# A change to a kernel

A Trainium2 kernel in raw Bass. Each change is traced through the code before it is run; then its result is given, and at the end why.

## The inputs

From the reference program:

~~~python
kernel_name = 'mk_perceiver_d1_seqx_r4_9545d5'
~~~

The reference program's inputs, by name, type and shape:

~~~text
x: float32 [2, 256, 256]
ctx_512: float32 [2, 4096, 128]
L0_xattn_Wq: float32 [256, 256]
L0_xattn_bq: float32 [256]
L0_xattn_Wk: float32 [128, 256]
L0_xattn_bk: float32 [256]
L0_xattn_Wv: float32 [128, 256]
L0_xattn_bv: float32 [256]
L0_xattn_Wo: float32 [256, 256]
L0_xattn_bo: float32 [256]
L0_attn_Wqkv_w: float32 [768, 256]
L0_attn_Wqkv_b: float32 [768]
L0_attn_proj: float32 [24, 16]
L0_attn_out_w: float32 [256, 256]
L0_attn_out_b: float32 [256]
L0_ffn_qw: float32 [256, 256]
L0_ffn_qb: float32 [256]
L0_ffn_kw: float32 [256, 64]
L0_ffn_kb: float32 [64]
L0_ffn_vw: float32 [256, 64]
L0_ffn_vb: float32 [64]
L0_ffn_ow: float32 [256, 256]
L0_ffn_ob: float32 [256]
L0_ffn_gate_w: float32 [256, 8]
L0_ffn_w1: float32 [8, 256, 512]
L0_ffn_w2: float32 [8, 512, 256]
L0_ffn_norm1_w: float32 [256]
L0_ffn_norm2_w: float32 [256]
~~~

## The kernel

This version passes the check below. Parts that the changes do not touch are left out, as marked.

~~~python
from contextlib import ExitStack
import concourse.bass as bass
from concourse import mybir
F32 = mybir.dt.float32
F32R = mybir.dt.float32r
BF16 = mybir.dt.bfloat16
F16 = mybir.dt.float16
ALU = mybir.AluOpType
ACT = mybir.ActivationFunctionType
AX = mybir.AxisListType
P = 128
B, L, D = 2, 256, 256
H, DH = 16, 16
NK, DC = 4096, 128
RT = B * L // P
KT = D // P
GH = 4
NG = B * H // GH
M = 24
E, FF, CAP = 8, 512, 160
TPB = NK // P
VW = DH + 1
# ... lines 23 to 66 left out
def build(nc, t_in, out):
    with ExitStack() as ctx:
        place = {}
        free = [-(-nc.sbuf_base // 64) * 64]
        def sb(name, shape, dt=F32, over=None, off=0):
            n = 2 if dt in (BF16, F16) else 4
            for x in shape[1:]:
                n *= x
            if over is None:
                at = free[0]
                free[0] += -(-n // 32) * 32
            else:
                at = place[over] + off
            place[name] = at
            return nc.alloc_sbuf_tensor_at(name, shape, dt, offset=at)
        def sem(name):
            return ctx.enter_context(nc.semaphore(name))
        ps = ctx.enter_context(nc.psum_tensor("ps", [P, 8, 512], F32))
        identf = sb("identf", [P, P])
        identb = sb("identb", [P, P], BF16)
        onesf = sb("onesf", [P, P])
        X = sb("X", [P, RT, D])
        lnx = sb("lnx", [P, RT, D])
        lnT = sb("lnT", [P, KT, B * L])
# ... lines 91 to 102 left out
        big = sb("big", [P, 2, GH, NK], BF16)
# ... lines 104 to 110 left out
        Vg = sb("Vg", [P, 2, TPB * GH * VW + 32 - VW])
# ... lines 112 to 172 left out
        def link_dve(ins):
            count["dve"] += 1
            ins.then_inc(s_dve_own, 1)
            nc.vector.wait_ge(s_dve_own, count["dve"])
# ... lines 177 to 180 left out
        def link_pool(ins):
            count["pool"] += 1
            ins.then_inc(s_pool_own, 1)
            nc.gpsimd.wait_ge(s_pool_own, count["pool"])
        xin = t_in["x"].rearrange("b (r p) d -> p (b r) d", p=P)
        cin = t_in["ctx_512"].rearrange("b (p t) c -> p b t c", p=P)
        def view(tensor_words, at, shape, dt=F32):
            n = 1
            for x in shape[1:]:
                n *= x
            words = n if dt == F32 else n // 2
            v = tensor_words[:, at:at + words]
            if dt != F32:
                v = v.bitcast(dt)
            if len(shape) == 2:
                return v
            names = "abcd"[:len(shape) - 1]
            return v.rearrange(f"p ({' '.join(names)}) -> p {' '.join(names)}",
                               **{c: x for c, x in zip(names, shape[1:])})
        bigw = big.rearrange("p a j n -> p (a j n)").bitcast(F32)
        ctxw = ctxT.rearrange("p b n -> p (b n)")
        kw_ = kpt.rearrange("p a n -> p (a n)")
        vgw = Vg.rearrange("p g n -> p (g n)")
        ptw = PT.rearrange("p a n -> p (a n)")
        QN = view(bigw, 0, [P, RT, H, P], BF16)
        KN = view(bigw, 4096, [P, RT, H, P], BF16)
        FQ = view(bigw, 8192, [P, RT, H, P], BF16)
        FK = view(bigw, 12288, [P, RT, H, P], BF16)
        wqkvT = view(ctxw, 512, [P, KT, 3 * D])
        projb = view(ctxw, 0, [P, 8 * M])
        w1 = view(ctxw, 0, [P, E, KT, FF])
        w2 = view(bigw, 8192, [P, E, FF // P, D])
        QK = view(kw_, 0, [P, RT, 2 * D])
        fq = view(kw_, 2048, [P, RT, H, M])
        fk = view(kw_, 3584, [P, RT, H, M])
        FKL = view(kw_, 5120, [P, RT, H, M], BF16)
        PG = view(kw_, 0, [P, 2, GH * L])
        As = view(kw_, 2048, [P, RT, H, VW])
        Gs = view(kw_, 3136, [P, RT, H, VW])
        xT = view(vgw, 0, [P, 2, KT, B * L])
        xsq = view(vgw, 2048, [P, RT, 2 * D])
        KSg = view(vgw, 0, [P, 2, 2 * GH * P], BF16)
# ... lines 223 to 229 stand in the diff
        woT2 = view(ptw, 2048, [P, KT, D])
        OTg = view(ptw, 2560, [P, L])
        wn1 = view(ptw, 1024, [P, D])
        wn2 = view(ptw, 1280, [P, D])
        gate = view(ptw, 1536, [P, KT, E])
        lowb = view(ptw, 1600, [P, 2, P], BF16)
        maskq = view(krw, 0, [P, 2, L], F16)
        maskk = view(krw, 256, [P, 2, L], F16)
        wmask = view(krw, 512, [P, 2, L])
        small = Qg.rearrange("p a r n -> p (a r n)")
        identh = sb("identh", [P, P], F16)
        biases = sb("biases", [P, 6 * D + 128])
        s_w2_in = sem("s_w2_in")
        s_proj_in = sem("s_proj_in")
        s_w3_in = sem("s_w3_in")
        s_experts_in = sem("s_experts_in")
        s_wT = sem("s_wT")
# ... lines 247 to 283 left out
        def slot_rows(j, n):
            return slice(64 * (j // 2) + DH * n, 64 * (j // 2) + DH * n + DH)
        def load_slots(sp, g, half):
# ... lines 287 to 289 left out
            elif g == 1 and half == 0:
                sp.wait_ge(s_spare_read, READ_NO["C", 7] + 1)
            ks = slice(2048 * half, 2048 * half + 2048)
            for j in range(GH):
                r = 64 * (g % 2) + DH * j
                for n, part in enumerate(KSL):
                    sp.dma_start(stack[slot_rows(j, n), g % 2, j % 2, ks].bitcast(F32),
                                 kparts[part][r:r + DH, ks]).then_inc(s_slots[g % 2][half], 16)
        def wait_loaded(eng, g, half):
            eng.wait_ge(s_slots[g % 2][half], SPI * (g // 2 + 1))
        def group_rows(pool, g):
# ... lines 301 to 304 left out
            for q in range(2):
# ... lines 306 to 311 left out
                ins = pool.tensor_tensor(slot(1), src, slot(0), ALU.subtract)
# ... lines 313 to 318 left out
        with nc.Block() as block:
            @block.sync
            def _(sp):
# ... lines 322 to 324 left out
                sp.dma_start(X[:, :, :], xin).then_inc(s_x_in, 16)
# ... lines 326 to 334 left out
                for t in range(2):
                    rows = stack[64 * t + SR:64 * t + MR, 0, :, :].bitcast(F32).rearrange("p j (c n) -> p (j c) n", n=512)
                    sp.dma_start(rows[:, 1:16, :],
                                 rows[:, 0:1, :].broadcast_to([MR - SR, 15, 512])).then_inc(s_ones_even, 16)
                for part, made in (("h", s_k_high), ("l", s_k_parts)):
                    sp.wait_ge(made, 4)
                    for j in range(GH):
                        for n in range(len(KSL)):
                            if KSL[n] == part:
                                sp.dma_start(stack[slot_rows(j, n), 0, j % 2, 0:2048].bitcast(F32),
                                             kparts[part][DH * j:DH * j + DH, 0:2048]).then_inc(s_slots[0][0], 16)
            @block.gpsimd
            def _(pool):
                pool.memset(onesf[:, :], 1.0).then_inc(s_const, 1)
                link_pool(pool.memset(identf[:, :], 0.0))
                link_pool(pool.affine_select(out=identf[:, :], in_=identf[:, :], compare_op=ALU.not_equal, fill=1.0,
                                             base=0, pattern=[[-1, P]], channel_multiplier=1))
                pool.tensor_copy(identb[:, :], identf[:, :]).then_inc(s_const, 1)
# ... lines 353 to 356 left out
            def _(act):
# ... lines 358 to 364 left out
                for k in range(KT):
                    act.wait_ge(s_rowsT, k + 1)
                    act.activation(lnT[:, k, :], LB[k], ACT.Copy).then_inc(s_rowsT_read, 1)
                act.wait_ge(s_wk_in, 32)
                for c in range(NCT + 1):
# ... lines 370 to 373 left out
                    if 3 <= c < 3 + RT:
                        act.wait_ge(s_q_made, c - 2)
                        act.activation(qf[:, c - 3, :], QB[(c - 3) % 2], ACT.Copy).then_inc(s_q_read, 1)
            @block.vector
            def _(dve):
# ... lines 379 to 381 left out
                dve.memset(Vg[:, :, :], 1.0).then_inc(s_ones_seed, 1)
                dve.wait_ge(s_x_in, 16)
                row_stats(dve, X)
                dve.tensor_scalar(ve[:, :], mv[:, :, 1], 1e-5, None, ALU.add).then_inc(s_var, 1)
                dve.wait_ge(s_std, 1)
                link_dve(dve.reciprocal(rs[:, :], sd[:, :]))
                for R in range(RT):
                    dve.tensor_scalar(lnx[:, R, :], X[:, R, :], mv[:, R, 0:1], rs[:, R:R + 1],
                                      ALU.subtract, ALU.mult).then_inc(s_rows_normed, 1)
                for c in range(NCT + 1):
# ... lines 392 to 394 left out
                    if c >= 1:
                        dve.wait_ge(s_k_high, c)
                        sl = slice(512 * c - 512, 512 * c)
                        dve.scalar_tensor_tensor(out=kl[:, sl], in0=KB[(c - 1) % 2], scalar=bkc[:, 0:1],
                                                 in1=kh[:, sl], op0=ALU.add,
                                                 op1=ALU.subtract).then_inc(s_k_parts, 1)
            @block.tensor
            def _(pe):
# ... lines 403 to 409 left out
                for c in range(NCT + 1):
# ... lines 411 to 424 left out
                    if 2 <= c < 2 + RT:
                        R = c - 2
                        if R == 0:
                            pe.wait_ge(s_wq_in, 32)
                            pe.wait_ge(s_rowsT_read, KT)
# ... lines 430 to 434 left out
        with nc.Block() as block:
            @block.sync
            def _(sp):
                load_slots(sp, 0, 1)
                sp.wait_ge(s_spare_read, READ_NO["C", 7] + 1)
# ... lines 440 to 467 left out
            def _(pool):
                for k in range(K0, KEND):
                    for kind, i in aux_of(k):
                        if kind == "K":
# ... lines 472 to 478 left out
                            pool.tensor_tensor(kl[:, sl], kr[:, i % 2, :], kh[:, sl], ALU.subtract).then_inc(s_k_parts, 1)
# ... lines 480 to 488 left out
                link_pool(pool.affine_select(out=maskq[:, :, :], in_=maskq[:, :, :], compare_op=ALU.is_ge,
                                             fill=-40000.0, base=0, pattern=[[P, 2], [-1, L]], channel_multiplier=1))
                link_pool(pool.affine_select(out=maskk[:, :, :], in_=maskk[:, :, :], compare_op=ALU.is_ge,
                                             fill=-40000.0, base=0, pattern=[[-P, 2], [1, L]], channel_multiplier=-1))
                link_pool(pool.affine_select(out=wmask[:, :, :], in_=wmask[:, :, :], compare_op=ALU.is_ge,
                                             fill=0.0, base=0, pattern=[[-P, 2], [1, L]], channel_multiplier=-1))
                link_pool(pool.affine_select(out=maskq[:, :, :], in_=maskq[:, :, :], compare_op=ALU.is_ge,
                                             fill=-40000.0, base=128, pattern=[[-P, 2], [1, L]],
                                             channel_multiplier=-1))
                link_pool(pool.affine_select(out=maskk[:, :, :], in_=maskk[:, :, :], compare_op=ALU.is_ge,
                                             fill=-40000.0, base=128, pattern=[[P, 2], [-1, L]],
                                             channel_multiplier=1))
# ... lines 501 to 514 left out
            def _(act):
                for k in range(K0, KEND + 3):
                    for s in (2 * k, 2 * k + 1):
                        if 0 <= s < SPG * NG:
# ... lines 519 to 521 left out
                            act.activation(PTs[s % 4], ST[s % 2], ACT.Exp, scale=SCALE).then_inc(s_probs, 1)
                    if k >= PPG and k % PPG == 0:
# ... lines 524 to 527 left out
                        act.activation(OTs[:, :], ACC[:, 0:L], ACT.Copy).then_inc(s_sums_read, 1)
                    for kind, i in aux_of(k):
                        if kind == "C":
                            act.wait_ge(s_spare_full, AUX_NO[kind, i] + 1)
                            act.activation(ctxT[:, 1, 512 * i:512 * i + 512], aux_bank(kind, i), ACT.Copy).then_inc(s_spare_read, 1)
# ... lines 533 to 538 left out
                        if kind in ("QS", "QT"):
                            act.wait_ge(s_spare_full, AUX_NO[kind, i] + 1)
                            act.activation((QSx if kind == "QS" else QTx)[:, i % 2].rearrange("p a n -> p (a n)"),
                                           aux_bank(kind, i), ACT.Copy).then_inc(s_spare_read, 1)
# ... lines 543 to 554 left out
            def _(dve):
                for k in range(K0, KEND + 3):
                    for n in units_of(k):
# ... lines 558 to 567 left out
                        if u == UPG - 1:
# ... lines 569 to 573 left out
                            dve.tensor_tensor(q[:, :, :, SR + 1], nm_, q[:, :, :, SR], ALU.subtract).then_inc(s_max_parts, 1)
                    for kind, i in aux_of(k):
                        a = AUX_NO[kind, i]
                        if kind == "OT":
# ... lines 578 to 582 left out
                            for q in range(2):
                                ins = dve.tensor_tensor(dst[:, q], o[:, q, :, 0:DH],
# ... lines 585 to 721 left out
        RH = [slice(0, 2), slice(2, 4)]
# ... lines 723 to 755 left out
        def residual_dve(dve, n, r, rows):
            for R in (2 * r, 2 * r + 1):
                dve.wait_ge(s_projected, RT * n + R + 1)
                ins = dve.tensor_tensor(rows[:, R, :], rows[:, R, :], PB[R], ALU.add)
            link_dve(ins)
        def slots_of(T, R, nh, first, step=1, w=DH):
            t = T[:, R, 0:nh, 0:P // w * w].rearrange("p h (s d) -> p h s d", d=w)
            return t[:, :, first:first + step + 1:step, :] if step > 1 else t[:, :, first, :]
        def both(x, nh, w=DH):
# ... lines 765 to 773 left out
        def lower_dve(dve, R, nk, n):
            q_ = QK[:, R, 0:D].rearrange("p (h d) -> p h d", d=DH)
            k_ = QK[:, R, D:D + DH * nk].rearrange("p (h d) -> p h d", d=DH)
            rest = att[:, 2 * (R % 2):2 * (R % 2) + 2, :].rearrange("p a n -> p (a n)")
# ... lines 778 to 824 left out
        with nc.Block() as block:
# ... lines 826 to 858 left out
            def _(dve):
# ... lines 860 to 907 left out
                for b in range(B):
                    ins = dve.tensor_tensor(ksub[:, 2 * b:2 * b + 2], sqs[:, 2 * b:2 * b + 2, 1],
                                            kls[:, b, :].unsqueeze(1).broadcast_to([P, 2, H]), ALU.add)
                link_dve(ins)
                for R in range(RT):
                    ins = dve.tensor_tensor(fk[:, R], logs(0, R), ksub[:, R, :].unsqueeze(2).broadcast_to([P, H, M]),
# ... lines 914 to 978 left out
        base = {n: 0 for n in ts}
        def attention(masked):
# ... lines 981 to 1027 left out
            with nc.Block() as block:
# ... lines 1029 to 1045 left out
                def _(pe):
# ... lines 1047 to 1125 left out
                    def sums(g, k, part):
# ... lines 1127 to 1130 left out
                        if k == 0 and g >= 1:
                            pe.wait_ge(*after("a_accg" if part else "a_acc", g))
# ... lines 1133 to 1140 left out
                        mm.then_inc(ts["a_pg" if part else "a_pv"], 1)
# ... lines 1142 to 1207 left out
                def copy_T(eng, kind, g):
# ... lines 1209 to 1213 left out
                    if uses[n][2] == "act":
                        eng.activation(o, i_, ACT.Copy).then_inc(ts["a_td_act"], 1)
# ... lines 1216 to 1218 left out
                def _(act):
                    def exps(g, k):
# ... lines 1221 to 1223 left out
                        act.activation(PTn[:, k, :], ps[:, 4:6, :], ACT.Exp, scale=SCALE).then_inc(ts["a_exp"], 1)
                    def sums_out(g):
# ... lines 1226 to 1228 left out
                        act.activation(OTs[:, :], ps[:, 6, 0:L], ACT.Copy).then_inc(ts["a_acc"], 1)
# ... lines 1230 to 1234 left out
                    for i in range(NG + 2):
# ... lines 1236 to 1239 left out
                        if masked and o >= 0:
# ... lines 1241 to 1243 left out
                            act.activation(OTg[:, :], ps[:, 7, 0:L], ACT.Copy).then_inc(ts["a_accg"], 1)
# ... lines 1245 to 1248 left out
                        if masked and i < NG:
                            if i >= 2:
                                act.wait_ge(*after("a_s", sg_no["G", i - 2, 1, 1] + 1))
# ... lines 1252 to 1266 left out
                def _(dve):
                    def bank_of(u):
                        return ps[:, SGB[sg_no[u] % len(SGB)], :].rearrange("p (j n) -> p j n", n=L)
                    def maxima(g, q, a):
# ... lines 1271 to 1274 left out
                        dve.tensor_reduce(nmall[:, 2 * b + q, at:at + 2], bank_of(u),
                                          AX.X, ALU.max, negate=True).then_inc(ts["a_sr"], 1)
                    def masked_features(g, k, a):
# ... lines 1278 to 1283 left out
                        dve.tensor_tensor(PG[:, k, 2 * L * a:2 * L * a + 2 * L].rearrange("p (j n) -> p j n", n=L)[:, :, r:L],
                                          bank_of(u)[:, :, r:L],
                                          wmask[:, k, r:L].unsqueeze(1).broadcast_to([P, 2, L - r]),
                                          ALU.mult).then_inc(ts["a_gm"], 1)
                        dve.wait_ge(*after("a_gm", n + 1))
                        dve.sem_inc(ts["a_sr"], 1)
# ... lines 1290 to 1300 left out
                    for i in range(NG + 2):
# ... lines 1302 to 1316 left out
                        if i < NG:
# ... lines 1318 to 1325 left out
                            dve.tensor_tensor(q_[:, :, :, SROWS + 2], nrs, q_[:, :, :, SROWS + 1],
                                              ALU.subtract).then_inc(ts["a_mp"], 1)
# ... lines 1328 to 1363 left out
        with nc.Block() as block:
            @block.vector
            def _(dve):
                link_dve(dve.tensor_scalar(t1, Y, 1e-24, None, ALU.max))
                for R in range(RT):
                    ins = dve.tensor_tensor(t2[:, R, :], qls[:, R, :], kls[:, R // 2, :], ALU.add)
                link_dve(ins)
                dve.sem_inc(s5["c_ln1"], 1)
# ... lines 1372 to 1378 left out
                dve.sem_inc(s5["c_ln1"], 1)
                a_ = [att[:, t, :].rearrange("p r (h d) -> p (r h) d", d=DH) for t in RH]
                link_dve(dve.reciprocal(t3, A16))
                for r in range(2):
                    ins = dve.tensor_tensor(a_[r], heads(As, r), by_head(t3, r), ALU.mult)
# ... lines 1384 to 1388 left out
                for r in range(2):
                    link_dve(dve.tensor_tensor(heads(Gs, r), heads(Gs, r), by_head(t0, r), ALU.mult))
                    dve.tensor_tensor(a_[r], a_[r], heads(Gs, r), ALU.add).then_inc(s_heads_out, 1)
                for r in range(2):
                    residual_dve(dve, 1, r, X)
                    ln_dve(dve, 2, r)
                for R in range(RT + 1):
                    if R < RT:
                        dve.wait_ge(s5["c_v"], R + 1)
                        dve.tensor_tensor(QK[:, R, 0:D + 64], ps[:, R, 0:D + 64], b_qkv3[:, 0:D + 64], ALU.add)\
                           .then_inc(s_qk_read, 1)
                        v_ = V2[:, R, 0:GH * VW].rearrange("p (h d) -> p h d", d=VW)
                        dve.tensor_tensor(v_[:, :, 0:DH], ps[:, R, D + 64:D + 128].rearrange("p (h d) -> p h d", d=DH),
                                          b_qkv3[:, D + 64:D + 128].rearrange("p (h d) -> p h d", d=DH), ALU.add)
# ... lines 1403 to 1421 left out
            def _(pool):
                pool.wait_ge(s_rowsT, 5 * KT)
                pool.wait_ge(s_rows_normed, 3 * RT)
                pool.tensor_tensor(lnx[:, :, :], lnx[:, :, :], b_o3.unsqueeze(1).broadcast_to([P, RT, D]), ALU.add)
# ... lines 1426 to 1428 left out
            def _(pe):
                for r in range(2):
                    pe.wait_ge(s_heads_out, r + 1)
                    rows_T_pe(pe, att, r)
                for R in range(RT):
                    if R % 2 == 0:
                        pe.wait_ge(s_rowsT_read, 6 + R // 2 + 1)
                    project_pe(pe, woT2, R)
                pe.wait_ge(s_w3_in, 128)
                kv = wk.rearrange("p (k n) -> p k n", k=KT)
                for R in range(RT):
                    if R % 2 == 0:
                        r = R // 2
                        pe.wait_ge(s_rows_normed, 2 * RT + 2 * r + 2)
                        rows_T_pe(pe, lnx, r)
                        pe.wait_ge(s_rowsT_read, 8 + r + 1)
                    for lo, hi, w in ((0, D, wq), (D, D + 128, kv)):
                        for k in range(KT):
                            mm = pe.matmul(ps[:, R, lo:hi], lnT[:, k, P * R:P * R + P], w[:, k, :],
# ... lines 1448 to 1455 stand in the diff
            return small[:, at:at + RT]
# ... lines 1457 to 1462 stand in the diff
            t = RH[r]
            half_stats(dve, rows, r)
            link_dve(dve.tensor_tensor(ve[:, t], mv[:, t, 0], mv[:, t, 0], ALU.mult))
            dve.scalar_tensor_tensor(out=ve[:, t], in0=ve[:, t], scalar=1e-6, in1=mv[:, t, 1],
                                     op0=ALU.add, op1=ALU.add).then_inc(s_var, 1)
            dve.wait_ge(s_std, 2 * n + r)
            link_dve(dve.reciprocal(rs[:, t], sd[:, t]))
            for R in (2 * r, 2 * r + 1):
                ins = dve.scalar_tensor_tensor(out=rows[:, R, :], in0=rows[:, R, :], scalar=rs[:, R:R + 1],
                                               in1=wn[:, :], op0=ALU.mult, op1=ALU.mult)
            link_dve(ins)
        with nc.Block() as block:
            @block.sync
            def _(sp):
                sp.dma_start(wn1[:, :], t_in["L0_ffn_norm1_w"].partition_broadcast(P)).then_inc(s7["m_wn"], 16)
                sp.dma_start(wn2[:, :], t_in["L0_ffn_norm2_w"].partition_broadcast(P)).then_inc(s7["m_wn"], 16)
                sp.dma_start(gate[:, :, :], t_in["L0_ffn_gate_w"].rearrange("(k p) e -> p k e", p=P)).then_inc(s7["m_wn"], 16)
                for b, r in enumerate(RH):
                    sp.wait_ge(s7["m_ln"], 3 + b)
                    sp.dma_start(out[b].rearrange("(r p) d -> p r d", p=P), X[:, r, :]).then_inc(s_out_stored, 16)
                sp.wait_ge(s_out_stored, 32)
            @block.gpsimd
            def _(pool):
                link_pool(pool.memset(lowb[:, :, :], 1.0))
                link_pool(pool.affine_select(out=lowb[:, 0, :], in_=lowb[:, 0, :], compare_op=ALU.is_gt, fill=0.0,
# ... lines 1488 to 1494 stand in the diff
                for r in range(2):
                    dve.tensor_tensor(att[:, RH[r], :].rearrange("p r (h d) -> p (r h) d", d=DH), heads(As, r),
                                      by_head(t1, r), ALU.mult).then_inc(s_heads_out, 1)
                dve.wait_ge(s7["m_wn"], 48)
                for r in range(2):
                    residual_dve(dve, 2, r, lnx)
                    rms_dve(dve, 3, r, lnx, wn1)
                    dve.sem_inc(s7["m_ln"], 1)
                dve.wait_ge(s7["m_sg"], 1)
                dve.wait_ge(s7["m_c"], 1)
                for first, (top, Mx) in enumerate(((top1, Ma), (top2, Mb))):
                    link_dve(dve.tensor_reduce(top, pr, AX.X, ALU.max))
                    link_dve(dve.tensor_tensor(tmp, pr, bc(top), ALU.is_equal))
                    link_dve(dve.tensor_tensor(tmp, tmp, ec, ALU.mult))
                    link_dve(dve.tensor_reduce(cm, tmp, AX.X, ALU.max))
# ... lines 1510 to 1544 stand in the diff
                rows_T_act(act, 5, 1)
# ... lines 1546 to 1560 stand in the diff
            def _(pe):
                for r in range(2):
                    pe.wait_ge(s_heads_out, 2 + r + 1)
                    rows_T_pe(pe, att, r)
                for R in range(RT):
                    if R % 2 == 0:
                        pe.wait_ge(s_rowsT_read, 10 + R // 2 + 1)
                    project_pe(pe, wo, R)
                for r in range(2):
                    pe.wait_ge(s7["m_ln"], r + 1)
                    rows_T_pe(pe, lnx, r)
                pe.wait_ge(s_rowsT_read, 7 * KT)
                for R in range(RT):
                    for k in range(KT):
# ... lines 1575 to 1613 stand in the diff
        'L0_ffn_ob', 'L0_ffn_gate_w', 'L0_ffn_w1', 'L0_ffn_w2', 'L0_ffn_norm1_w', 'L0_ffn_norm2_w']
def kernel(**inputs):
    import numpy as _np
    import concourse.bacc as _bacc
    from concourse import mybir as _mybir
    from concourse.bass_utils import run_bass_kernel_spmd as _run
    nc = _bacc.Bacc("TRN2", target_bir_lowering=False, num_devices=1)
    arrays, aps = {}, {}
    for name in _INS:
        a = _np.ascontiguousarray(inputs[name])
        arrays[f"in_{name}_dram"] = a
        aps[name] = nc.dram_tensor(f"in_{name}_dram", a.shape, _mybir.dt.from_np(a.dtype), kind="ExternalInput").ap()
    out = nc.dram_tensor("out_0_dram", (B, L, D), F32, kind="ExternalOutput").ap()
    build(nc, aps, out)
    r = _run(nc, [arrays], core_ids=[0])
    return r.results[0]["out_0_dram"]
~~~

## The check

Each version is built for the chip and then run in the instruction-level simulator with its race detector on. The run must end, and the outputs must be finite and agree with the reference within bounds. A version can fail by a data race, a semaphore race, a deadlock, NaN or inf, wrong values, a read of memory that it has not written, or a refusal by the build. The simulator fills memory that was never written with NaN and refuses most reads of bytes that still belong to an earlier tile.

## Change 1, to the kernel above

~~~diff
--- before.py
+++ after.py
@@ -223,7 +223,6 @@
         FQT = view(vgw, 1024, [P, 2, 2 * GH * P], BF16)
         FKT = view(vgw, 2048, [P, 2, 2 * GH * P], BF16)
         FKLT = view(vgw, 3072, [P, 2, 2 * GH * P], BF16)
-        hT = view(kw_, 0, [P, 2, FF // P, B * L])
         acc = view(ptw, 0, [P, RT, D])
         krw = kr.rearrange("p a n -> p (a n)")
         wraw = view(kw_, 2048, [P, 8, D])
@@ -1448,8 +1447,10 @@
                                            start=(k == 0), stop=(k == KT - 1))
                     mm.then_inc(s5["c_v"], 1)
         attention(False)
-        s7 = {n: sem(n) for n in ("m_wn", "m_ln", "m_lg", "m_sg", "m_M", "m_rk", "m_h", "m_g", "m_y",
-                                  "m_acc", "m_c")}
+        s7 = {n: sem(n) for n in ("m_wn", "m_ln", "m_lg", "m_sg", "m_M", "m_rk", "m_rows_high", "m_rows_low",
+                                  "m_weights", "m_rank1", "m_rankT", "m_rankT_read", "m_onehot", "m_gathered",
+                                  "m_slots", "m_slotsT", "m_slotsT_read", "m_ranks_all", "m_turned", "m_h", "m_g",
+                                  "m_y", "m_y_high", "m_y_low", "m_out", "m_c", "m_c_index")}
         def c8(at):
             return small[:, at:at + RT * E].rearrange("p (r e) -> p r e", e=E)
         def c1(at):
@@ -1457,6 +1458,28 @@
         pr, Ma, Mb, wt, ec, tmp = c8(0), c8(32), c8(64), c8(96), c8(128), c8(160)
         Mbf = small[:, 192:208].bitcast(BF16).rearrange("p (r e) -> p r e", e=E)
         top1, top2, rcp, cm = c1(224), c1(228), c1(232), c1(236)
+        rank1 = c8(256)
+        NT = E + 2
+        GW = D + E
+        G = sb("G", [P, 4, RT, P], F32R, over="big")
+        C = sb("C", [P, NT, B * L], F32R, over="big", off=4 * 2048)
+        yx = sb("yx", [P, 2, 2, D], F32R, over="big", off=4 * 7168)
+        lx = sb("lx", [P, 2, RT, GW], F32R, over="Vg")
+        hT = view(kw_, 0, [P, E, FF // P, CAP])
+        sT = view(kw_, 5120, [P, E, KT, CAP])
+        xg = view(vgw, 2112, [P, 2, GW])
+        slot1 = view(vgw, 2640, [P, CAP])
+        pick = view(vgw, 2800, [P, NT, P], BF16)
+        rankT = view(vgw, 3440, [P, B * L], BF16)
+        ws = view(vgw, 3696, [P, NT])
+        index1 = view(vgw, 3708, [P, 2])
+        FIRST = (8, 0, 1, 2, 3, 9, 4, 5, 6, 7)
+        AFTER = (0, 1, 2, 3, 8, 4, 5, 6, 7, 9)
+        DOWNS = ((), (0,), (1,), (2,), (3, 4), (5,), (6,), (7,), (8, 9))
+        SUMS = ((), (), (0,), (1,), (2,), (3, 4), (5,), (6,), (7, 8, 9))
+        TURNS_AT = tuple((e,) if e < 6 else (2 * e - 6, 2 * e - 5) for e in range(E))
+        UP = [ps[:, 0, 0:2 * CAP], ps[:, 1, 0:2 * CAP]]
+        GB_, CB_, TB_, YB_ = ps[:, 2, 0:GW], ps[:, 3, :], ps[:, 4, 0:2 * P], ps[:, 5, :]
         def bc(x):
             return x.unsqueeze(2).broadcast_to([P, RT, E])
         def rms_dve(dve, n, r, rows, wn):
@@ -1488,7 +1511,23 @@
                                              base=0, pattern=[[1, P]], channel_multiplier=-1))
                 link_pool(pool.iota(ec[:, :, :], pattern=[[0, RT], [-1, E]], base=E, channel_multiplier=0,
                                     allow_small_or_imprecise_dtypes=True))
+                link_pool(pool.iota(slot1, pattern=[[1, CAP]], base=1, channel_multiplier=0,
+                                    allow_small_or_imprecise_dtypes=True))
+                link_pool(pool.iota(index1[:, 0:1], pattern=[[0, 1]], base=1, channel_multiplier=1,
+                                    allow_small_or_imprecise_dtypes=True))
                 pool.sem_inc(s7["m_c"], 1)
+                link_pool(pool.memset(pick[0:E], 0.0))
+                link_pool(pool.affine_select(out=pick[0:E, 0:E, :], in_=pick[0:E, 0:E, :], compare_op=ALU.not_equal,
+                                             fill=1.0, base=0, pattern=[[-1, E], [0, P]], channel_multiplier=1))
+                rest = pick[0:E, E:NT, :].rearrange("p t (j n) -> p (t j) n", n=CAP - P)
+                link_pool(pool.affine_select(out=rest, in_=rest, compare_op=ALU.not_equal,
+                                             fill=1.0, base=0, pattern=[[-1, E], [0, CAP - P]], channel_multiplier=1))
+                pool.sem_inc(s7["m_c"], 1)
+                for r in range(2):
+                    pool.wait_ge(s7["m_rows_high"], r + 1)
+                    t = RH[r]
+                    pool.tensor_tensor(lx[:, 1, t, 0:D], lnx[:, t, :], lx[:, 0, t, 0:D].bitcast(F32),
+                                       ALU.subtract).then_inc(s7["m_rows_low"], 1)
             @block.vector
             def _(dve):
                 link_dve(dve.reciprocal(t1, A16))
@@ -1510,35 +1549,69 @@
                     link_dve(dve.tensor_tensor(Mx, tmp, bc(cm), ALU.is_equal))
                     if first == 0:
                         link_dve(dve.scalar_tensor_tensor(out=pr, in0=Ma, scalar=-4.0, in1=pr, op0=ALU.mult, op1=ALU.add))
+                link_dve(dve.tensor_tensor(Mbf, Ma, Mb, ALU.add))
+                dve.sem_inc(s7["m_M"], 1)
                 link_dve(dve.scalar_tensor_tensor(out=rcp, in0=top1, scalar=1e-6, in1=top2, op0=ALU.add, op1=ALU.add))
                 link_dve(dve.reciprocal(rcp, rcp))
                 link_dve(dve.tensor_tensor(tmp, Ma, bc(top1), ALU.mult))
                 link_dve(dve.tensor_tensor(wt, Mb, bc(top2), ALU.mult))
+                dve.wait_ge(s7["m_rk"], 1)
+                dve.scalar_tensor_tensor(out=rank1, in0=ps[:, 7, 0:RT * E].rearrange("p (r e) -> p r e", e=E),
+                                         scalar=1.0, in1=Mbf, op0=ALU.add, op1=ALU.mult).then_inc(s7["m_rank1"], 1)
                 link_dve(dve.tensor_tensor(wt, wt, tmp, ALU.add))
                 link_dve(dve.tensor_tensor(wt, wt, bc(rcp), ALU.mult))
-                link_dve(dve.tensor_tensor(Mbf, Ma, Mb, ALU.add))
-                dve.sem_inc(s7["m_M"], 1)
-                dve.wait_ge(s7["m_rk"], 1)
-                link_dve(dve.tensor_scalar(tmp, ps[:, 7, 0:RT * E].rearrange("p (r e) -> p r e", e=E), float(CAP), None,
-                                           ALU.is_lt))
-                link_dve(dve.tensor_tensor(wt, wt, tmp, ALU.mult))
-                link_dve(dve.tensor_copy(acc[:, :, :], lnx[:, :, :]))
-                for e in range(E):
-                    for R in range(RT):
-                        if R % 2 == 0:
-                            dve.wait_ge(s7["m_y"], 2 * e + R // 2 + 1)
-                        y_ = ps[:, 4 + 2 * (e % 2) + R // 2, D * (R % 2):D * (R % 2) + D]
-                        ins = dve.scalar_tensor_tensor(out=acc[:, R, :], in0=y_,
-                                                       scalar=wt[:, R, e:e + 1], in1=acc[:, R, :], op0=ALU.mult,
-                                                       op1=ALU.add)
-                        ins.then_inc(s7["m_acc"], 1)
-                        if e == E - 1 and R % 2 == 1:
-                            r = R // 2
-                            dve.wait_ge(s7["m_acc"], RT * e + R + 1)
-                            rms_dve(dve, 4, r, acc, wn2)
-                            dve.tensor_tensor(X[:, RH[r], :], X[:, RH[r], :], acc[:, RH[r], :],
-                                              ALU.add).then_inc(s7["m_ln"], 1)
-                    dve.wait_ge(s7["m_acc"], RT * (e + 1))
+                link_dve(dve.tensor_copy(lx[:, 0, :, D:GW], wt))
+                dve.tensor_tensor(lx[:, 1, :, D:GW], wt, lx[:, 0, :, D:GW].bitcast(F32),
+                                  ALU.subtract).then_inc(s7["m_weights"], 1)
+                for j in range(4):
+                    q = slice(32 * j, 32 * j + 32)
+                    dve.tensor_scalar(index1[q, 1:2], index1[q, 0:1], float(P - 32 * j), None,
+                                      ALU.add).then_inc(s7["m_c_index"], 1)
+                def one_hot(i):
+                    t = FIRST[i]
+                    if i == 0:
+                        dve.wait_ge(s7["m_rank1"], 1)
+                    if i >= 4:
+                        dve.wait_ge(s7["m_gathered"], i - 3)
+                    if t < E:
+                        o = G[:, i % 4]
+                        n = slot1[:, 0:P].unsqueeze(1).broadcast_to([P, RT, P])
+                        k = rank1[:, :, t].unsqueeze(2).broadcast_to([P, RT, P])
+                    else:
+                        e0 = 4 * (t - E)
+                        o = G[:, i % 4].rearrange("p r (j n) -> p r j n", j=4)
+                        n = slot1[:, P:CAP].unsqueeze(1).unsqueeze(1).broadcast_to([P, RT, 4, CAP - P])
+                        k = rank1[:, :, e0:e0 + 4].unsqueeze(3).broadcast_to([P, RT, 4, CAP - P])
+                    dve.tensor_tensor(o, n, k, ALU.is_equal).then_inc(s7["m_onehot"], 1)
+                def turned(n):
+                    t = AFTER[n]
+                    dve.wait_ge(s7["m_ranks_all"], n + 1)
+                    if n == 0:
+                        dve.wait_ge(s7["m_c_index"], 4)
+                    c = 0 if t < E else 1
+                    dve.tensor_scalar(C[:, t, :], CB_, index1[:, c:c + 1], None, ALU.is_equal).then_inc(s7["m_turned"], 1)
+                def low_part(n):
+                    t = AFTER[n]
+                    dve.wait_ge(s7["m_y_high"], n + 1)
+                    dve.scalar_tensor_tensor(out=yx[:, n % 2, 1, :], in0=YB_[:, D * (n % 2):D * (n % 2) + D],
+                                             scalar=ws[:, t:t + 1], in1=yx[:, n % 2, 0, :].bitcast(F32), op0=ALU.mult,
+                                             op1=ALU.subtract).then_inc(s7["m_y_low"], 1)
+                for i in range(4):
+                    one_hot(i)
+                for e in range(E + 1):
+                    if e + 4 < NT:
+                        one_hot(e + 4)
+                    for n in TURNS_AT[e] if e < E else ():
+                        turned(n)
+                    for n in DOWNS[e]:
+                        low_part(n)
+                dve.wait_ge(s7["m_out"], NT)
+                for r in range(2):
+                    t = RH[r]
+                    link_dve(dve.tensor_tensor(acc[:, t, :], ps[:, 6 + r, :].rearrange("p (q n) -> p q n", q=2),
+                                               lnx[:, t, :], ALU.add))
+                    rms_dve(dve, 4, r, acc, wn2)
+                    dve.tensor_tensor(X[:, t, :], X[:, t, :], acc[:, t, :], ALU.add).then_inc(s7["m_ln"], 1)
             @block.scalar
             def _(act):
                 rows_T_act(act, 5, 0)
@@ -1546,15 +1619,59 @@
                 for r in range(2):
                     ln_act(act, 3, r)
                     rows_T_act(act, 6, r)
+                for r in range(2):
+                    act.wait_ge(s7["m_ln"], r + 1)
+                    act.activation(lx[:, 0, RH[r], 0:D], lnx[:, RH[r], :], ACT.Copy).then_inc(s7["m_rows_high"], 1)
                 act.wait_ge(s7["m_lg"], 1)
                 act.activation(pr, ps[:, 6, 0:RT * E].rearrange("p (r e) -> p r e", e=E), ACT.Sigmoid).then_inc(s7["m_sg"], 1)
-                for e in range(E):
-                    for f in range(FF // P):
-                        n = 4 * e + f
-                        act.wait_ge(s7["m_h"], n + 1)
-                        if e >= 2:
-                            act.wait_ge(s7["m_y"], 2 * (e - 1))
-                        act.activation(hT[:, e % 2, f, :], ps[:, n % 4, :], ACT.Gelu).then_inc(s7["m_g"], 1)
+                act.wait_ge(s7["m_rankT"], 1)
+                act.activation(rankT[0:E, :], CB_[0:E, :], ACT.Copy).then_inc(s7["m_rankT_read"], 1)
+                def slots_out(i):
+                    t = FIRST[i]
+                    act.wait_ge(s7["m_gathered"], i + 1)
+                    if i >= 2:
+                        act.wait_ge(s7["m_slotsT"], i - 1)
+                    act.activation(xg[:, i % 2, 0:D], GB_[:, 0:D], ACT.Copy)
+                    if t < E:
+                        ins = act.activation(ws[:, t:t + 1], GB_[:, D + t:D + t + 1], ACT.Copy)
+                    else:
+                        for j in range(4):
+                            q, c = slice(32 * j, 32 * j + 32), D + 4 * (t - E) + j
+                            ins = act.activation(ws[q, t:t + 1], GB_[q, c:c + 1], ACT.Copy)
+                    ins.then_inc(s7["m_slots"], 1)
+                def slotsT_out(i):
+                    t = FIRST[i]
+                    act.wait_ge(s7["m_slotsT"], i + 1)
+                    if t < E:
+                        o, x = sT[:, t, :, 0:P], TB_.rearrange("p (k n) -> p k n", k=KT)
+                    else:
+                        o = sT[:, 4 * (t - E):4 * (t - E) + 4, :, P:CAP]
+                        x = TB_.rearrange("p (k j n) -> p j k n", k=KT, j=4)
+                    act.activation(o, x, ACT.Copy).then_inc(s7["m_slotsT_read"], 1)
+                def high_part(n):
+                    t = AFTER[n]
+                    act.wait_ge(s7["m_y"], n + 1)
+                    act.wait_ge(s7["m_slots"], FIRST.index(t) + 1)
+                    if n >= 2:
+                        act.wait_ge(s7["m_out"], n - 1)
+                    act.activation(yx[:, n % 2, 0, :], YB_[:, D * (n % 2):D * (n % 2) + D], ACT.Copy,
+                                   scale=ws[:, t:t + 1]).then_inc(s7["m_y_high"], 1)
+                slots_out(0)
+                for i in range(1, 4):
+                    slots_out(i)
+                    slotsT_out(i - 1)
+                for e in range(E + 1):
+                    if e < E:
+                        for u in range(2):
+                            act.wait_ge(s7["m_h"], 2 * e + u + 1)
+                            act.activation(hT[:, e, 2 * u:2 * u + 2, :], UP[u].rearrange("p (f n) -> p f n", f=2),
+                                           ACT.Gelu).then_inc(s7["m_g"], 1)
+                    if e + 4 < NT:
+                        slots_out(e + 4)
+                    if e + 3 < NT:
+                        slotsT_out(e + 3)
+                    for n in DOWNS[e]:
+                        high_part(n)
                 ln_act(act, 4, 0)
                 ln_act(act, 4, 1)
             @block.tensor
@@ -1575,39 +1692,98 @@
                         mm = pe.matmul(ps[:, 6, E * R:E * R + E], lnT[:, k, P * R:P * R + P], gate[:, k, :],
                                        start=(k == 0), stop=(k == KT - 1))
                 mm.then_inc(s7["m_lg"], 1)
-                def up(e):
-                    for f in range(FF // P):
-                        n = 4 * e + f
-                        if n >= 4:
-                            pe.wait_ge(s7["m_g"], n - 3)
-                        for k in range(KT):
-                            mm = pe.matmul(ps[:, n % 4, :], w1[:, e, k, P * f:P * f + P], lnT[:, k, :],
-                                           start=(k == 0), stop=(k == KT - 1))
-                        mm.then_inc(s7["m_h"], 1)
-                pe.wait_ge(s_experts_in, 256)
-                up(0)
                 pe.wait_ge(s7["m_M"], 1)
                 for R in range(RT):
                     for r in range(R + 1):
                         mm = pe.matmul(ps[:, 7, E * R:E * R + E], lowb[:, 0 if r == R else 1, :], Mbf[:, r, :],
                                        start=(r == 0), stop=(r == R))
                 mm.then_inc(s7["m_rk"], 1)
-                for e in range(E):
-                    if e + 1 < E:
-                        up(e + 1)
+                pe.wait_ge(s7["m_rank1"], 1)
+                for R in range(RT):
+                    mm = pe.transpose(CB_[0:E, P * R:P * R + P], rank1[:, R, :], identf[:, :])
+                mm.then_inc(s7["m_rankT"], 1)
+                def gather(i):
+                    pe.wait_ge(s7["m_onehot"], i + 1)
+                    if i == 0:
+                        pe.wait_ge(s7["m_weights"], 1)
+                        pe.wait_ge(s7["m_rows_high"], 2)
+                        pe.wait_ge(s7["m_rows_low"], 2)
+                    else:
+                        pe.wait_ge(s7["m_slots"], i)
                     for R in range(RT):
-                        if e == 1 and R == 0:
-                            pe.wait_ge(s7["m_acc"], 1)
-                        if R % 2 == 0 and e >= 2:
-                            pe.wait_ge(s7["m_acc"], RT * (e - 1))
-                        if R == 0:
-                            pe.wait_ge(s7["m_g"], 4 * (e + 1))
-                        for f in range(FF // P):
-                            mm = pe.matmul(ps[:, 4 + 2 * (e % 2) + R // 2, 256 * (R % 2):256 * (R % 2) + 256],
-                                           hT[:, e % 2, f, P * R:P * R + P], w2[:, e, f, :],
-                                           start=(f == 0), stop=(f == FF // P - 1))
-                        if R % 2 == 1:
-                            mm.then_inc(s7["m_y"], 1)
+                        for part in range(2):
+                            mm = pe.matmul(GB_, G[:, i % 4, R, :], lx[:, part, R, :],
+                                           start=(R == 0 and part == 0), stop=(R == RT - 1 and part == 1))
+                    mm.then_inc(s7["m_gathered"], 1)
+                def slots_T(i):
+                    pe.wait_ge(s7["m_slots"], i + 1)
+                    if i >= 1:
+                        pe.wait_ge(s7["m_slotsT_read"], i)
+                    for k in range(KT):
+                        mm = pe.transpose(TB_[:, P * k:P * k + P], xg[:, i % 2, P * k:P * k + P], identf[:, :])
+                    mm.then_inc(s7["m_slotsT"], 1)
+                def ranks_all(n):
+                    if n == 0:
+                        pe.wait_ge(s7["m_rankT_read"], 1)
+                        pe.wait_ge(s7["m_c"], 2)
+                    else:
+                        pe.wait_ge(s7["m_turned"], n)
+                    pe.matmul(CB_, pick[0:E, AFTER[n], :], rankT[0:E, :], start=True, stop=True)\
+                      .then_inc(s7["m_ranks_all"], 1)
+                def up(e):
+                    pe.wait_ge(s7["m_slotsT_read"], FIRST.index(e) + 1)
+                    for f in range(FF // P):
+                        u = f // 2
+                        if e >= 1 and f % 2 == 0:
+                            pe.wait_ge(s7["m_g"], 2 * (e - 1) + u + 1)
+                        for k in range(KT):
+                            mm = pe.matmul(UP[u][:, CAP * (f % 2):CAP * (f % 2) + CAP], w1[:, e, k, P * f:P * f + P],
+                                           sT[:, e, k, :], start=(k == 0), stop=(k == KT - 1))
+                        if f % 2:
+                            mm.then_inc(s7["m_h"], 1)
+                def down(n):
+                    t = AFTER[n]
+                    o = YB_[:, D * (n % 2):D * (n % 2) + D]
+                    pe.wait_ge(s7["m_g"], 2 * (t if t < E else 4 * (t - E) + 3) + 2)
+                    if n >= 2:
+                        pe.wait_ge(s7["m_y_low"], n - 1)
+                    for f in range(FF // P):
+                        if t < E:
+                            mm = pe.matmul(o, hT[:, t, f, 0:P], w2[:, t, f, :], start=(f == 0), stop=(f == FF // P - 1))
+                        else:
+                            for j in range(4):
+                                e = 4 * (t - E) + j
+                                mm = pe.matmul(o[32 * j:32 * j + 32, :], hT[:, e, f, P:CAP], w2[:, e, f, :],
+                                               start=(f == 0), stop=(f == FF // P - 1))
+                    mm.then_inc(s7["m_y"], 1)
+                def combine(n):
+                    t = AFTER[n]
+                    pe.wait_ge(s7["m_y_low"], n + 1)
+                    pe.wait_ge(s7["m_turned"], n + 1)
+                    for R in range(RT):
+                        for part in range(2):
+                            mm = pe.matmul(ps[:, 6 + R // 2, D * (R % 2):D * (R % 2) + D], C[:, t, P * R:P * R + P],
+                                           yx[:, n % 2, part, :], start=(n == 0 and R % 2 == 0 and part == 0),
+                                           stop=(n == NT - 1 and part == 1), skip_group_check=True)
+                    mm.then_inc(s7["m_out"], 1)
+                pe.wait_ge(s_experts_in, 256)
+                gather(0)
+                for i in range(1, 4):
+                    gather(i)
+                    slots_T(i - 1)
+                for e in range(E + 1):
+                    if e < E:
+                        up(e)
+                    if e + 4 < NT:
+                        gather(e + 4)
+                    if e + 3 < NT:
+                        slots_T(e + 3)
+                    for n in TURNS_AT[e] if e < E else ():
+                        ranks_all(n)
+                    for n in DOWNS[e]:
+                        down(n)
+                    for n in SUMS[e]:
+                        combine(n)
 _INS = ['x', 'ctx_512', 'L0_xattn_Wq', 'L0_xattn_bq', 'L0_xattn_Wk', 'L0_xattn_bk', 'L0_xattn_Wv', 'L0_xattn_bv',
         'L0_xattn_Wo', 'L0_xattn_bo', 'L0_attn_Wqkv_w', 'L0_attn_Wqkv_b', 'L0_attn_proj', 'L0_attn_out_w',
         'L0_attn_out_b', 'L0_ffn_qw', 'L0_ffn_qb', 'L0_ffn_kw', 'L0_ffn_kb', 'L0_ffn_vw', 'L0_ffn_vb', 'L0_ffn_ow',
~~~

### Trace

**Step 1. Hunks in order.**
- The old `hT` view on `kw_` goes.
- `s7` grows to 27 names and loses `m_acc`.
- New views: `rank1` on `small`; `G`, `C`, `yx` over `big`; `lx` over `Vg`; `hT` and `sT` on `kw_`; `xg`, `slot1`, `pick`, `rankT`, `ws`, `index1` on `vgw`. Schedules `FIRST`, `AFTER`, `DOWNS`, `SUMS`, `TURNS_AT`. PSUM: `UP` banks 0 and 1, `GB_` 2, `CB_` 3, `TB_` 4, `YB_` 5, sums in 6 and 7.
- Pool: `slot1`, `index1`, `pick`, low part of `lx`.
- DVE: ranks, weights, one-hots, `turned`, `low_part`, closing sum.
- ACT: `lx` high part, `rankT`, `slots_out`, `slotsT_out`, Gelu, `high_part`.
- PE: `gather`, `slots_T`, `ranks_all`, `up`, `down`, `combine`.

**Step 2. Do the overlays collide?** In words on `big`: G is 4·4·128 = 2048, C is 10·512 = 5120 and ends at 7168, yx is 1024 and ends at 8192. `w2` starts at 8192 and ends at 16384, the size of `big`. On `Vg` (2·2191 = 4382): lx 2112, xg to 2640, slot1 to 2800, pick to 3440, rankT to 3696, ws to 3706, index1 3708 to 3710. On `kw_`: hT is 8·4·160 = 5120, and sT ends at 7680. `As` at 2048 is read before `s_heads_out`, long before the first Gelu writes hT. The sizes of `kpt` and `Qg` are left out. What is printed is disjoint.

**Step 3. Ranks and one-hots.** `rank1 = (ps7 + 1.0) * Mbf` is written after `m_rk`; PE transposes it after `m_rank1`. Tokens beyond rank 160 match no slot. `index1[q,1:2]` is p+1+128−32j, that is 129+d for p = 32j+d, which matches `slot1[:, P:CAP]` = 129..160. `rest` gives row e ones where the flat (t j) index equals e, so tile 8 serves experts 0..3 and tile 9 experts 4..7. `rankT` in BF16 is exact through 256; larger ranks round but stay above 160. The values agree.

**Step 4. Is every F32R operand written before use?** G comes from `one_hot`, C from `turned`, yx from `high_part` and `low_part`, all written under the F32R names. `lx[:,0]` rows come from ACT, `lx[:,1]` rows from Pool, the weight columns from DVE. `gather(0)` waits `m_weights` 1, `m_rows_high` 2, `m_rows_low` 2. For `lx` this is closed by those three waits.

**Step 5. Rings.** `one_hot(4)` waits `m_gathered` 1, so G slot 0 is free. `slots_out(2)` waits `m_slotsT` 1, freeing xg half 0. `gather(i)` waits `m_slots` i, so bank 2 has been read out. `slots_T(i)` waits `m_slotsT_read` i for bank 4. `ranks_all(n)` waits `m_turned` n for bank 3. `up(e)` waits for Gelu of the same `u`, so banks 0 and 1 alternate as whole banks. In every one of these, the whole bank has been read before PE returns to it.

**Step 6. Deadlock?** Middle trip e=4: PE does up(4), gather(8), slots_T(7), ranks_all(4), down(3), down(4), combine(2). `down(4)` waits `m_y_low` 3, given by low_part(2) in trip 3. `high_part(4)` waits `m_out` 3, given by combine(2), which PE reaches without needing high_part(4). Last trip e=8: down(8) waits y_low 7, down(9) waits y_low 8 (low_part(7), trip 7), then combine(7), (8), (9). `high_part(8)` waits `m_out` 7, from combine(6) in trip 7; `high_part(9)` waits `m_out` 8, from combine(7). No cycle is found.

**Step 7. Accumulation bits in banks 6 and 7.** In combine(0), R=0 part 0 has start, clearing bank 6; R=1 has no start and overwrites columns 256:512 where the bits are clear. R=2 does the same for bank 7. All later tiles accumulate. In `down(8)`-type tiles with t ≥ E, four j groups interleave, but each sits in its own 32-partition quadrant, and the Trainium skill's PSUM page treats groups in different quadrants as independent. Sound.

**Step 8. Bank 5: can PE write one half while ACT or DVE reads the other?** `YB_` is one bank, and `o = YB_[:, D * (n % 2):D * (n % 2) + D]` puts consecutive tiles in its two halves. The only guard is `if n >= 2: pe.wait_ge(s7["m_y_low"], n - 1)`, which says that tile n−2 has been read. It says nothing of tile n−1.

Trip for n=0 and n=1. ACT in e=1: Gelu(1), slots_out(5), slotsT_out(4), then high_part(0), reading bank 5 columns 0:256. PE in e=2: up(2) needs `m_slotsT_read` 4 and `m_g` 3, then 4; gather(6) needs `m_onehot` 7 and `m_slots` 6; slots_T(5) needs `m_slots` 6 and `m_slotsT_read` 5; ranks_all(2) needs `m_turned` 2; down(1) needs `m_g` 4. Those ACT counts are all met before high_part(0) is issued. On DVE, one_hot(6) in e=2 does follow low_part(0).

**Step 9. Correction to the n=0 case.** `gather(6)` waits `m_onehot` 7, that is one_hot(6), which DVE issues after low_part(0); low_part(0) itself waits `m_y_high` 1. So high_part(0) is complete, and low_part(0) at least precedes that increment in DVE's FIFO. The n=1 pair is thus closed. The one-hots end at index 9, in e=5, and trips with two downs need their own check.

**Step 10. The pair down(3), down(4) in e=4.** PE issues down(3), which gives `m_y` 4, and straight after it down(4), with `m_g` 8 (Gelu(3), already met) and `m_y_low` 3 (already met by one_hot(7)'s order). Nothing on PE stands between. ACT's `high_part(3)` is released by `m_y` 4 and `m_out` 2, and reads columns 256:512 of bank 5 on all 128 partitions. down(4) is at that time writing columns 0:256 of bank 5, with 16 matmuls over the four quadrants. low_part(3) on DVE reads the same bank with no order against down(4) either. The same recurs for down(8) and down(9) in e=8: down(9) waits only y_low 8, while high_part(8) follows `m_y` 9.

The bytes are disjoint, but the PSUM page counts any two engines in one bank × quadrant as colliding, disjoint columns included, and asks for guards by bank. No wait closes this.

**Step 11. Remaining places.** In the tail DVE waits `m_out` 10 before banks 6 and 7, so they are quiet. `ws` reaches low_part through `m_y_high`. `out` stores wait `m_ln` 3 and 4, matching two increments after the two early ones.

**Step 12. Weighing.** Values, rings and deadlock come out sound. The finding is bank 5, shared by halves: PE's down(4) beside ACT's high_part(3), unordered and nearly sure to overlap in time. If conflicts are judged by bank, it is the first fault met; if only by bytes, nothing found here stops the run. The forecast is a PSUM bank conflict, with real doubt over whether disjoint halves are flagged.

Verdict before the run: it fails with a data race (chance of passing: 45 in 100).

### Result

The version failed with a data race.

~~~text
PsumBankConflict: PSUM bank conflict (core 0): Activation READ(ps) and the earlier PE WRITE(ps) both use PSUM bank 5, partitions 0-31, and nothing orders them: the earlier instruction is PE instruction #4451 and engine Activation is only synchronized with PE instructions through #4442.
Prior Instruction I-10880 :  PE Matmult out=[dt.float32@ps_set+2560:[[4096, 32], [1, 256]]] in=[dt.float32@big_67_set+8704:[[16384, 128], [1, 256]], dt.float32@kpt_71_set+448:[[8192, 128], [1, 32]]] start_tensor_calc=False stop_tensor_calc=False tile_size=(128, 32) tile_position=(0, 0) 
Current Instruction I-10534 : ACT Activation wait:S[m_out]>=2 out=[dt.float32r@yx_10190_set+512:[[1024, 128], [1, 256]]] in=[dt.float32@ps_set+2816:[[4096, 128], [1, 256]], 0, dt.float32@Vg_73_set+3699:[[4382, 128], [1, 1]], 0] func=ActivationFunctionType.Copy  update:S[m_y_high]++1
~~~

## Trying a fix

Step 10 found it. The ACT read waits `m_out` 2 at `ps_set+2816`: `high_part(3)`. The PE write at `ps_set+2560`, with `kpt` offset 448, is `down(4)`, tile 8, j=0, f=2. Before each down, bank 5 needs the previous tile's `low_part`, hence `m_y_low` n.

~~~diff
--- before.py
+++ after.py
@@ -1746,6 +1746,6 @@
                     o = YB_[:, D * (n % 2):D * (n % 2) + D]
                     pe.wait_ge(s7["m_g"], 2 * (t if t < E else 4 * (t - E) + 3) + 2)
-                    if n >= 2:
-                        pe.wait_ge(s7["m_y_low"], n - 1)
+                    if n >= 1:
+                        pe.wait_ge(s7["m_y_low"], n)
                     for f in range(FF // P):
                         if t < E:
~~~

`m_y_low` n follows both `high_part(n-1)` and `low_part(n-1)`, so bank 5 is quiet before `down(n)`; ACT and DVE reads of neighbouring tiles are ordered too. The risk is a deadlock in the double trips: `low_part(3)` needs only `m_out` 2 and `low_part(8)` only `m_out` 7, both given in earlier PE trips. No cycle appears. A fault hidden behind this one remains the main doubt. Chance of passing: 85 in 100.

The patched version passed the check.

The run confirms that waiting for `m_y_low` n clears the reported conflict and that no cycle arises; the patched version was not run on a chip. The patch cures the fault: the changed wait also guards `down(8)` and `down(9)`. It gives up the overlap of a down with the reads of the previous tile, which touch the same quadrants of bank 5 and so must not run beside it.

## Why change 1 failed

The deciding rule is in the Trainium skill's page on PSUM: two engines in one bank × 32-partition quadrant collide, disjoint columns included. Before the change, successive experts used different banks through `4 + 2 * (e % 2) + R // 2`, and the `m_acc` waits freed whole banks before PE returned.

A chip would be harmed if the accesses overlap: the page reports `PSUM_COLLISION` and wrong data for colliding reads.

The trace in hindsight. Step 10 decided it, and its naming of `down(4)` against `high_part(3)` holds.

One clause there is false: `m_y_low` 3 "already met by one_hot(7)'s order". DVE issues `one_hot(7)` before `low_part(2)` in trip 3; `one_hot(8)` in trip 4 follows it, and `gather(8)` waits for that.

Step 10 also leaves out `down(8)` against `high_part(7)`: in e=8 no gather or `ranks_all` intervenes, and `combine(6)` waits only for `m_y_low` 7. The failing run stopped before it could report that pair or `down(9)` against `high_part(8)`. The patched version orders both, by `m_y_low` 8 and 9. Step 10 misses a pair of readers as well: ACT's `high_part(4)` waits for `m_y` 5 and `m_out` 3, and neither follows DVE's `low_part(3)`, so two engines could read bank 5 at once, which the page counts as a collision. The patch orders them too, since `down(4)` now follows `low_part(3)`.

Step 7 mislabels its tiles: `down(8)` runs t=7, and the tiles with t ≥ E are `down(4)` and `down(9)`; its finding on the quadrants stands.

Step 2 rested on unprinted sizes; the message's row of 8192 for `kpt` covers the end of `sT` at 7680. Step 12's doubt over disjoint halves is settled: they are flagged.

To carry over. When a double buffer is made from two column halves of one PSUM bank, on the same quadrants, check that accesses by different engines to the two halves are ordered against each other, especially in loop trips that issue two writes in a row and so lose the incidental waits between them.
